# A change to a kernel

A Trainium2 kernel in raw Bass. Each change is traced through the code before it is run; then its result is given, and at the end why.

## The inputs

From the reference program:

~~~python
kernel_name = 'mk_adj_resnorm_d2_adj_r2_8f942a'
_drawn_inputs = setup_inputs
def setup_inputs(seed: int=0):
    np.random.seed(seed)
    _w = jnp.asarray
    def _rec_inputs():
        import jax
        import jax.numpy as jnp
        _gk = jax.random.key(seed)
        x = -0.000929 + 1 * jax.random.normal(jax.random.fold_in(_gk, 1), (8192, 128), jnp.float32)
        _a = jax.random.bernoulli(jax.random.fold_in(_gk, 2), 0.000244141, (8192, 8192))
        _a = jnp.logical_or(_a, jnp.swapaxes(_a, -1, -2))
        _a = jnp.logical_or(_a, jnp.eye(8192, dtype=bool))
        _af = _a.astype(jnp.float32)
        adj = _af
        return (x, adj)
    x, adj = _rec_inputs()
    def _L0_gnn_setup():
        import jax, jax.numpy as jnp
        import numpy as np
        N = 4096
        F_IN = 128
        H = 2
        DH = 64
        NEG = -1000000000.0
        key = jax.random.key(seed)
        k1, k2, k3, k4, k5 = jax.random.split(key, 5)
        node_features = jax.random.normal(k1, (N, F_IN), dtype=jnp.float32)
        adj = (jax.random.uniform(k2, (N, N)) < 32.0 / N).astype(jnp.float32)
        adj = jnp.maximum(adj, jnp.eye(N, dtype=jnp.float32))
        W = jax.random.normal(k3, (H, F_IN, DH), dtype=jnp.float32) * 0.1
        a_self = jax.random.normal(k4, (H, DH), dtype=jnp.float32) * 0.1
        a_neigh = jax.random.normal(k5, (H, DH), dtype=jnp.float32) * 0.1
        bias = jnp.zeros((H * DH,), dtype=jnp.float32)
        return {'node_features': node_features, 'adj_matrix': adj, 'W': W, 'a_self': a_self, 'a_neigh': a_neigh, 'bias': bias}
    _L0_gnn_all = _L0_gnn_setup()
    _L0_gnn_in = {k: v for k, v in _L0_gnn_all.items() if k in ('W', 'a_self', 'a_neigh', 'bias')}
    del _L0_gnn_all
    def _L1_gnn_setup():
        import jax, jax.numpy as jnp
        import numpy as np
        N, D = (4096, 128)
        EDGE_PROB = 0.005
        COS_EPS = 1e-08
        key = jax.random.key(seed)
        kx, ka = jax.random.split(key)
        x = jax.random.normal(kx, (N, D), dtype=jnp.float32)
        adj = (jax.random.uniform(ka, (N, N)) < EDGE_PROB).astype(jnp.float32)
        return {'t': jnp.float32(0.0), 'x': x, 'adj': adj, 'alpha': jnp.float32(0.5), 'beta': jnp.float32(1.0)}
    _L1_gnn_all = _L1_gnn_setup()
    _L1_gnn_in = {k: v for k, v in _L1_gnn_all.items() if k in ('t', 'alpha', 'beta')}
    del _L1_gnn_all
    return {'x': x, 'adj': adj, 'L0_gnn_W': _L0_gnn_in['W'], 'L0_gnn_a_self': _L0_gnn_in['a_self'], 'L0_gnn_a_neigh': _L0_gnn_in['a_neigh'], 'L0_gnn_bias': _L0_gnn_in['bias'], 'L1_gnn_t': _L1_gnn_in['t'], 'L1_gnn_alpha': _L1_gnn_in['alpha'], 'L1_gnn_beta': _L1_gnn_in['beta']}
def setup_inputs(seed=0):
    import zlib
    import numpy as np
    out = dict(_drawn_inputs(seed))
    spreads = {'L0_gnn_bias': (0.0, 0.1)}
    factors = {}
    for name, (base, spread) in spreads.items():
        noise = np.random.default_rng([zlib.crc32(name.encode()), seed]).standard_normal(out[name].shape)
        drawn = base * np.exp(spread * noise) if base else spread * noise
        out[name] = jnp.asarray(drawn.astype(out[name].dtype))
    for name, factor in factors.items():
        out[name] = (out[name] * factor).astype(out[name].dtype)
    return out
~~~

## The kernel

This version passes the check below. Parts that the changes do not touch are left out, as marked.

~~~python
from contextlib import ExitStack
import concourse.bass as bass
from concourse import mybir
from concourse.alu_op_type import AluOpType as ALU
ACT = mybir.ActivationFunctionType
F32 = mybir.dt.float32
F16 = mybir.dt.float16
I32 = mybir.dt.int32
U32 = mybir.dt.uint32
BF16 = mybir.dt.bfloat16
AX_X = mybir.AxisListType.X
RMAX = bass.bass_isa.ReduceOp.max
P = 128
# ... lines 14 to 16 left out
def graph_layers_kernel(nc, x, adj, W, a_self, a_neigh, bias, t_in, alpha, beta, out):
    N, D = x.shape
    H, _, DH = W.shape
    NT = N // P
    GB = 4
    GW = GB * P
    NG = N // GW
    CJ = 4
    RING = 4
    CYC = CJ * RING
    TURNS = NT // CYC
    WC = D + H
    VC = 3 * WC + 1
    XC = 2 * D + 2
    DC = 2 * D
    AC = DC + D + 1
# ... lines 33 to 36 left out
    QT = 4
    NQ = NT // QT
# ... lines 39 to 42 left out
    SLOTS = 16
    ROW = D + 2
    OWN_ABS, OWN_IS, OWN_LIST = ROW, ROW + 1, ROW + 2 + SLOTS
    OWN = OWN_LIST + SLOTS
    LISTED = OWN - ROW
    THIRDS = 3
    SIZES = (4, 8, SLOTS)
    PARTS = 16
    NDQ = 4
# ... lines 52 to 59 left out
    scratch_own = nc.dram_tensor("scratch_own", (N, OWN), F32, kind="Internal").ap()
# ... lines 61 to 63 left out
    with ExitStack() as ctx:
        def sb(name, shape, dt):
            return ctx.enter_context(nc.sbuf_tensor(name, shape, dt))
        def sem(name):
            return ctx.enter_context(nc.semaphore(name))
        psum = ctx.enter_context(nc.psum_tensor("psum", [P, 8, 512], F32))
        ring = sb("ring", [P, RING, CJ, GW], F32)
        ring_bf = ring[:].bitcast(BF16).rearrange("p r t (w e) -> p r t w e", e=2)
        nodes = sb("nodes", [P, NT, ROW], F32)
# ... lines 73 to 80 left out
        rows = [piece.rearrange("p (b s c) -> p b s c", b=QT, s=SLOTS) for piece in
# ... lines 82 to 92 left out
        order_i = carve(NT, I32)
        node_ix = carve(NT, I32)
# ... lines 95 to 101 left out
        G = wide[:].rearrange("p (t c) -> p t c", c=WC)
# ... lines 103 to 113 left out
        ones32 = wide[:, rest:rest + P]
        own = [ring[:].rearrange("p r t w -> p (r t w)")[:, i * QT * OWN:(i + 1) * QT * OWN].rearrange(
# ... lines 116 to 120 left out
        xT = edge
        ta = sb("ta", [P, GB, D], F32)
        tb = sb("tb", [P, GB, D], F32)
# ... lines 124 to 128 left out
        own_ix, store_ix = (u_flat[:, i * THIRDS * QT:(i + 1) * THIRDS * QT].bitcast(U32).rearrange(
            "p (h c) -> p h c", h=THIRDS) for i in range(2))
        quotient = u_flat[:, 2 * THIRDS * QT:3 * THIRDS * QT].rearrange("p (h c) -> p h c", h=THIRDS)
        ident = sb("ident", [P, P], F32)
        Wx = sb("Wx", [P, WC], F32)
        zeros = sb("zeros", [P, VC + 1], BF16)
        ones16 = sb("ones16", [P, P], F16)
        bias_bc = sb("bias_bc", [P, D], F32)
        total_bc = sb("total_bc", [P, D], F32)
        a_bc = bias_bc
        deg = sb("deg", [P, NT], F32)
        norm2 = sb("norm2", [P, NT], F32)
# ... lines 141 to 161 stand in the diff
        mhalf = sb("mhalf", [P, GB], F32)
        x_in = [sem(f"x_in{k}") for k in range(4)]
# ... lines 164 to 167 left out
        chunk_in = [sem(f"chunk_in{s}") for s in range(RING)]
# ... lines 169 to 172 left out
        xT_ps = sem("xT_ps")
        xT_sb = sem("xT_sb")
# ... lines 175 to 180 stand in the diff
        eh_ready = sem("eh_ready")
        part_hi = sem("part_hi")
        rest1 = sem("rest1")
        part_mid = sem("part_mid")
        table_ready = sem("table_ready")
        scal_ready = sem("scal_ready")
        scal_exp = sem("scal_exp")
        sums_ready = sem("sums_ready")
# ... lines 189 to 208 left out
        unit_ps = sem("unit_ps")
        unit_hi_ready = sem("unit_hi_ready")
        unit_ready = sem("unit_ready")
        dx_f32 = sem("dx_f32")
        dx_hi_ready = sem("dx_hi_ready")
        dx_ready = sem("dx_ready")
# ... lines 215 to 218 left out
        edge_ready = sem("edge_ready")
        hi_ready = sem("hi_ready")
        lo_ready = sem("lo_ready")
        split_free = sem("split_free")
        acc_ready = sem("acc_ready")
        diff_summed = sem("diff_summed")
        u_free = sem("u_free")
        att_copied = sem("att_copied")
        out_ready = sem("out_ready")
        stored = sem("stored")
        row_free = sem("row_free")
        dis_ready = sem("dis_ready")
        dve_chain = sem("dve_chain")
        dve_chain1 = sem("dve_chain1")
        wait_carrier = sem("wait_carrier")
        pool_wait_carrier = sem("pool_wait_carrier")
# ... lines 235 to 243 stand in the diff
        coef_ready = sem("coef_ready")
        diag_ready = sem("diag_ready")
# ... lines 246 to 251 left out
        g_out = sem("g_out")
        g_stored = [sem(f"g_stored{i}") for i in range(THIRDS)]
# ... lines 254 to 260 stand in the diff
                else:
                    with engine.If(taken > sizes[0]):
                        choose(sizes[1:])
                    with engine.Else():
# ... lines 265 to 269 left out
        def _(sp):
            sp.dma_start(Wx[:, 0:D].rearrange("p (h d) -> p h d", h=H),
                         W.rearrange("h f d -> f h d")).then_inc(w_in, 16)
            sp.dma_start(a_bc[:], a_neigh.rearrange("h d -> (h d)").partition_broadcast(P)).then_inc(a_in, 16)
            sp.dma_start(alpha_t, alpha.rearrange("a b -> (a b)").partition_broadcast(P)).then_inc(ab_in, 16)
            sp.dma_start(beta_t, beta.rearrange("a b -> (a b)").partition_broadcast(P)).then_inc(ab_in, 16)
            for k in range(4):
                sp.dma_start(nodes[:, k * (NT // 4):(k + 1) * (NT // 4), 0:D], x_quarters[k]).then_inc(x_in[k], 16)
            sp.wait_ge(wx_ready, 1)
            sp.dma_start(bias_bc[:], bias.partition_broadcast(P)).then_inc(bias_in, 16)
            def load_chunks(layer):
                with sp.Fori(0, NG) as g:
                    with sp.Fori(0, TURNS) as turn:
                        for s in range(RING):
                            sp.wait_ge(chunk_free, layer * NG * TURNS * RING + (g * TURNS + turn) * RING + s + 1)
# ... lines 285 to 292 stand in the diff
                    for third in range(THIRDS):
                        sp.wait_ge(g_stored[third], (q3 + 1) * QT * 16)
                        sp.sem_inc(g_out_free, 1)
                sp.wait_ge(g_stored[0], (NQ // THIRDS + 1) * QT * 16)
                sp.sem_inc(g_out_free, 1)
            sp.nop()
        @block.gpsimd
        def _(pool):
# ... lines 301 to 303 left out
            pool.memset(ident[:], 0.0).then_inc(consts, 1)
            pool.wait_ge(consts, 4)
            pool.affine_select(out=ident[:], in_=ident[:], compare_op=ALU.not_equal, fill=1.0, base=0,
                               pattern=[[-1, P]], channel_multiplier=1).then_inc(consts, 1)
            pool.memset(bits[:], 0.0).then_inc(consts, 1)
            for r in range(BITS):
                pool.wait_ge(consts, 6 + r)
# ... lines 311 to 318 stand in the diff
                pool.tensor_tensor(rstd, var, mhalf[:, 0:GB], ALU.pow).then_inc(rstd_ready, 1)
# ... lines 320 to 332 stand in the diff
                        pool.wait_ge(unit_ps, q2 * 2 + 1)
                        pool.tensor_tensor(unit_f[b], nodes[:, tiles, 0:D],
                                           rnorm[:, tiles].unsqueeze(2).broadcast_to([P, QT, D]),
                                           ALU.mult).then_inc(unit_f32, 1)
                with pool.Fori(0, NG) as g:
# ... lines 338 to 340 left out
                    pool.dma_start(out_groups[g], tb[:]).then_inc(stored, 16)
                    pool.wait_ge(stored, g * 16 + 16)
# ... lines 343 to 373 stand in the diff
                def store(q, third):
                    pool.wait_ge(g_out, q + 1)
                    pool.sem_inc(pool_wait_carrier, 1)
                    for b in range(QT):
# ... lines 378 to 418 stand in the diff
                act.activation(V[:, tiles, WC:2 * WC], G[:, tiles, :], ACT.Copy).then_inc(part_mid, 1)
            with act.Fori(0, NG) as g:
                tiles = bass.ds(g * GB, GB)
                act.wait_ge(sums_ready, g + 1)
                act.wait_ge(words_used, g + 1)
                for b in range(GB):
                    act.activation(words[:, b, 0:NW], psum[:, GB + b, 0:NW], ACT.Copy).then_inc(words_free, 1)
                act.wait_ge(elu_in, g + 1)
                act.activation(tb[:], tb[:], ACT.Exp).then_inc(elu_exp, 1)
                act.wait_ge(rows_ready, g + 1)
                act.dma_start(scratch_groups[g], nodes[:, tiles, :]).then_inc(rows_stored, 16)
                act.dma_start(own_groups[g][:, :, 0:ROW], nodes[:, tiles, :]).then_inc(rows_stored, 16)
# ... lines 431 to 437 stand in the diff
                               scale=beta_scale).then_inc(score_exp, 1)
            with act.If(dense > 0):
                with act.Fori(0, NQ) as q:
                    tiles = bass.ds(q * QT, QT)
                    act.activation(xsplit[:, tiles, 0:D], nodes[:, tiles, 0:D], ACT.Copy,
                                   scale=SPLIT).then_inc(x1_hi, 1)
                with act.Fori(0, NQ // 2) as q2:
                    for b in range(2):
# ... lines 446 to 449 left out
                        act.wait_ge(unit_ps, q + 2)
# ... lines 451 to 453 left out
                with act.Fori(0, NG) as g:
                    with act.Fori(0, TURNS) as turn:
                        base = act.snap((g * TURNS + turn) * CYC)
                        for k in range(CYC):
                            exp_scores((k + 1) % SB, base + k + 1)
                            act.wait_ge(edge_ready, base + k + 2)
                            act.wait_ge(split_free, base + k + 1)
                            act.activation(edge_hi[:, k % NH, :], edge[:, k % NE, :], ACT.Copy).then_inc(hi_ready, 1)
                    act.wait_ge(diff_summed, g + 2)
                    act.wait_ge(u_free, g + 1)
                    act.activation(u[:, :, 0:D + 1], acc[:, :, DC:AC], ACT.Copy).then_inc(att_copied, 1)
            with act.Else():
                def near_weights(q, third, size):
# ... lines 467 to 470 left out
                    for d in range(PARTS):
                        act.wait_ge(diag_used, q * PARTS + d + 1)
                        for k in range(QT * size // PARTS):
                            b, s = divmod(d * (QT * size // PARTS) + k, size)
                            last = act.activation(diag[d % NDQ][:, k, :], ident[:], ACT.Copy,
                                                  scale=coef[third][:, b, 1 + s:2 + s])
                        last.then_inc(diag_ready, 1)
# ... lines 478 to 483 left out
        def _(pe):
            pe.sem_inc(chunk_free, RING)
            pe.sem_inc(sums_free, GB)
            pe.sem_inc(words_free, GB)
            pe.sem_inc(diag_used, NDQ)
            pe.sem_inc(near_read, THIRDS)
# ... lines 490 to 507 stand in the diff
                    pe.wait_ge(xT_sb, q2 * 2 + b + 1)
# ... lines 509 to 523 stand in the diff
                            pe.wait_ge(sums_free, g * GB + b + 1)
                            pe.wait_ge(words_free, g * GB + b + 1)
# ... lines 526 to 544 stand in the diff
                sweep(0, D, True)
                with pe.Fori(0, NQ) as q:
                    for t in range(QT):
                        for part in (0, D + 1):
                            nc.tensor.matmul(psum[:, 0, 0:D], ones16[:], xsplit[:, q * QT + t, part:part + D],
                                             start=False, stop=False, skip_group_check=True)
                sweep(0, D, False).then_inc(total_ps, 1)
                with pe.Fori(0, NQ // 2) as q2:
                    pe.wait_ge(unit_ready, q2 * 2 + 1)
                    for b in range(2):
                        pe.wait_ge(unit_f32, q2 * 2 + b + 1)
                        for t in range(QT):
                            last = nc.tensor.transpose(psum[:, GB + b, t * P:(t + 1) * P], unit_f[b][:, t, :], ident[:])
                        last.then_inc(unit_ps, 1)
                pe.wait_ge(unit_ready, NQ + 1)
                pe.wait_ge(dx_ready, NQ + 1)
                pe.wait_ge(total_read, 1)
                def scores(bank, tile, group):
# ... lines 563 to 566 left out
                    nc.tensor.matmul(psum[:, GB + bank, :], lo_j, hi_i, start=False, stop=True).then_inc(score_ps, 1)
                for n in range(AHEAD):
                    scores(n, n, 0)
                with pe.Fori(0, NG) as g:
# ... lines 571 to 574 left out
                    with pe.Fori(0, TURNS) as turn:
# ... lines 576 to 578 left out
                        for s in range(RING):
                            pe.wait_ge(chunk_in[s], (g * TURNS + turn + NG * TURNS + 1) * 16)
                            for t in range(CJ):
                                k = s * CJ + t
                                pe.wait_ge(edge_ready, base + k + 1)
# ... lines 584 to 591 left out
                                pe.wait_ge(lo_ready, base + k + 2)
                                for b in range(GB):
                                    w_hi = edge_hi[:, k % NH, b * P:(b + 1) * P]
                                    w_lo = edge_lo[:, k % NH, b * P:(b + 1) * P]
                                    first = nc.tensor.matmul(psum[:, b, DC:AC], w_hi, xsplit[:, j, 0:D + 1],
                                                             start=False, stop=False, skip_group_check=True)
                                    if t == CJ - 1 and b == 0:
                                        first.then_inc(chunk_free, 1)
                                    nc.tensor.matmul(psum[:, b, DC:DC + D], w_hi, xsplit[:, j, D + 1:2 * D + 1],
                                                     start=False, stop=False, skip_group_check=True)
                                    last = nc.tensor.matmul(psum[:, b, DC:AC], w_lo, xsplit[:, j, 0:D + 1],
                                                            start=False, stop=False, skip_group_check=True)
                                last.then_inc(split_free, 1)
                    for b in range(GB):
# ... lines 606 to 612 stand in the diff
                        nc.tensor.matmul(psum[:, 7, 0:D], ones32, nodes[:, q * QT + t, 0:D],
                                         start=False, stop=False, skip_group_check=True)
                sweep(7, D, False).then_inc(total32_ps, 1)
                pe.wait_ge(total32_read, 1)
                def near_sums(q, third, size):
                    pe.wait_ge(near_read, q + 1)
                    for d in range(PARTS):
                        pe.wait_ge(diag_ready, q * PARTS + d + 1)
                        for k in range(QT * size // PARTS):
                            b, s = divmod(d * (QT * size // PARTS) + k, size)
                            last = nc.tensor.matmul(psum[:, third, b * D:(b + 1) * D], diag[d % NDQ][:, k, :],
                                                    rows[third][:, b, s, 0:D], start=s == 0, stop=s == size - 1)
                        last.then_inc(diag_used, 1)
# ... lines 626 to 631 left out
        def _(dve):
# ... lines 633 to 644 left out
            def settled():
                dve.sem_inc(wait_carrier, 1)
            link = Chain(dve_chain)
            def per_tile(ap):
                return ap.unsqueeze(2).broadcast_to([P, GB, D])
# ... lines 650 to 655 stand in the diff
            dve.wait_ge(a_in, 16)
            link(v.tensor_tensor(ta[:, 0, :], Wx[:, 0:D], a_bc[:], ALU.mult))
            v.tensor_reduce(Wx[:, D:WC], ta[:, 0, :].rearrange("p (h d) -> p h d", h=H), AX_X,
                            ALU.add).then_inc(wx_ready, 1)
            dve.wait_ge(ab_in, 32)
            link(v.tensor_scalar(neg_beta, beta_t, -1.0, None, ALU.mult))
            v.tensor_scalar(beta_scale, beta_t, 1.0 / (SPLIT * SPLIT), None, ALU.mult)
            v.tensor_tensor(neg_abs, beta_t, neg_beta, ALU.min).then_inc(scal_ready, 1)
# ... lines 664 to 692 stand in the diff
            v.tensor_scalar(sig_s, sig, 1.0 / SPLIT, None, ALU.mult)
            v.tensor_scalar(neg_sig, sig, -1.0, None, ALU.mult)
            link(v.tensor_scalar(n_c0, c0, float(N), None, ALU.mult))
            FIRST = link.n
            def centre(y, link, done):
# ... lines 698 to 702 left out
                v.tensor_scalar(var, ss, 1.0 / D, LN_EPS, ALU.mult, ALU.add).then_inc(done, 1)
            def quotient_and_norm(g, tiles):
                dve.wait_ge(sums_ready, g + 1)
                v.tensor_scalar(counts_deg(tiles), psum[:, 0:GB, 3 * WC], 1.0, None, ALU.mult)
                for b in range(GB):
                    v.tensor_reduce(u[:, b, :], psum[:, b, 0:3 * WC].rearrange("p (k c) -> p c k", k=3), AX_X,
                                    ALU.add).then_inc(sums_free, 1)
# ... lines 710 to 716 left out
                v.tensor_scalar(tb[:], ta[:], 0.0, None, ALU.min).then_inc(elu_in, 1)
# ... lines 718 to 776 left out
            def dense_layer():
# ... lines 778 to 808 left out
                with dve.Fori(0, NG) as g:
                    with dve.Fori(0, TURNS) as turn:
# ... lines 811 to 821 left out
                        for k in range(CYC):
# ... lines 823 to 825 left out
                            v.tensor_tensor(edge_lo[:, k % NH, :], edge[:, k % NE, :], edge_hi[:, k % NH, :],
                                            ALU.subtract).then_inc(lo_ready, 1)
# ... lines 828 to 830 left out
                    v.tensor_reduce(ta[:], acc[:, :, 0:DC].rearrange("p b (k c) -> p b c k", k=2), AX_X,
                                    ALU.add).then_inc(diff_summed, 1)
                    dve.wait_ge(att_copied, g + 2)
# ... lines 834 to 837 left out
                    dve.wait_ge(row_free, g + 1)
                    v.tensor_tensor(tb[:], u[:, :, 0:D], all_tiles(total_bc[:]), ALU.add).then_inc(u_free, 1)
                    dve.wait_ge(u_free, g + 2)
                    link1(v.tensor_tensor(tb[:], tb[:], per_tile(nn), ALU.mult))
                    dve.wait_ge(diff_summed, g + 2)
                    link1(v.tensor_tensor(ta[:], ta[:], per_tile(mean), ALU.mult))
                    link1(v.tensor_tensor(ta[:], ta[:], tb[:], ALU.add))
                    link1(v.scalar_tensor_tensor(out=tc[:], in0=nodes[:, tiles, 0:D], scalar=neg_sig, in1=ta[:],
                                                op0=ALU.mult, op1=ALU.add))
                    centre(tc[:], link1, var_ready)
                    dve.wait_ge(rstd_ready, g + NG + 1)
                    v.tensor_tensor(tb[:], ta[:], per_tile(rstd), ALU.mult).then_inc(out_ready, 1)
# ... lines 850 to 857 stand in the diff
                    for b in range(QT):
                        near(v.tensor_tensor(prod[b % 2][:, 0:size, :], near_rows[:, b, 0:size, 0:D],
                                             mine[:, b, 0:D].unsqueeze(1).broadcast_to([P, size, D]), ALU.mult))
                        ins = v.tensor_reduce(cosine[:, b, 1:size + 1], prod[b % 2][:, 0:size, :], AX_X, ALU.add)
# ... lines 862 to 869 left out
                    taken = mine[:, :, OWN_IS:OWN_IS + size + 1]
# ... lines 871 to 888 left out
                def weigh(q, third, base):
                    reach = dve.value_load(due_i[0:1, bass.ds(q, 1)], min_val=16 * QT,
                                           max_val=16 * QT * SLOTS * (NQ // THIRDS + 1))
                    def quad(size):
                        dve.wait_ge(gathered[third], reach)
                        coefficients(q, third, base, size)
                    by_size(dve, q, quad)
                def finish(q, third, base):
# ... lines 897 to 903 left out
                    v.tensor_tensor(tc[:], ta[:], sums, ALU.add).then_inc(near_read, 1)
                    dve.wait_ge(near_read, q + THIRDS + 1)
                    centre(tc[:], near, g_var)
                    dve.wait_ge(g_out_free, q + 1)
                    v.tensor_copy(store_ix[:, third, :], node_ix[:, bass.ds(q * QT, QT)].bitcast(U32))
# ... lines 909 to 917 stand in the diff
                LINKS_AB = LINKS_A + LINKS_B
                weigh(0, 0, 0)
                with dve.Fori(0, NQ // THIRDS) as q3:
                    for third in range(THIRDS):
                        q = q3 * THIRDS + third
                        base = dve.snap(q * LINKS_AB + LINKS_A)
                        next_own((q + THIRDS) % NQ, third)
                        weigh(q + 1, (third + 1) % THIRDS, base)
# ... lines 926 to 931 stand in the diff
                tiles = bass.ds(g * GB, GB)
                link.start(dve.snap(g * LINKS0 + FIRST))
# ... lines 934 to 938 left out
                                ALU.min).then_inc(rows_ready, 1)
# ... lines 940 to 949 stand in the diff
                link(v.max(out=order[:, k:k + 8], in_=counts[:]))
                if k + 8 < NT:
                    link(v.match_replace(out=counts[:], in_to_replace=order[:, k:k + 8], in_values=counts[:],
                                         imm_value=0.0))
# ... lines 954 to 977 stand in the diff
                gathered_layer()
            dve.nop()
# ... lines 980 to 998 left out
~~~

## The check

Each version is built for the chip and then run in the instruction-level simulator with its race detector on. The run must end, and the outputs must be finite and agree with the reference within bounds. A version can fail by a data race, a semaphore race, a deadlock, NaN or inf, wrong values, a read of memory that it has not written, or a refusal by the build. The simulator fills memory that was never written with NaN and refuses most reads of bytes that still belong to an earlier tile.

## Change 1, to the kernel above

~~~diff
--- before.py
+++ after.py
@@ -141,21 +141,22 @@
         node_id = sb("node_id", [P, NT], F32)
         bits = sb("bits", [P, WPT], BF16)
         counts = sb("counts", [P, NT], F32)
-        longest = sb("longest", [P, NQ + 1], F32)
-        most = sb("most", [P, NQ + 1], F32)
-        steps = sb("steps", [P, NQ + 1], I32)
+        longest = sb("longest", [P, NT + 1], F32)
+        most = psum[:, 7, 0:NT + 1]
+        steps = sb("steps", [P, NT + 1], I32)
         due = sb("due", [P, NT], F32)
         due_i = sb("due_i", [P, NT], I32)
         degree = sb("degree", [P, NT], F32)
         node_q = sb("node_q", [P, GB], F32)
         sm = sb("sm", [P, 40], F32)
-        shorts = sm[:, 38:39]
+        peak = sm[:, 38:39]
         smax, negmax = sm[:, 0:H], sm[:, 2:2 + H]
         alpha_t, beta_t = sm[:, 4:5], sm[:, 5:6]
         neg_beta, neg_abs, c0 = sm[:, 6:7], sm[:, 7:8], sm[:, 8:9]
         beta_scale, sig, neg_sig, n_c0, sig_s = sm[:, 9:10], sm[:, 10:11], sm[:, 11:12], sm[:, 12:13], sm[:, 13:14]
         mean, ss, var, rstd, nn = (sm[:, 16 + 4 * i:20 + 4 * i] for i in range(5))
-        gmax = sm[:, 36:36 + H]
+        ones_k = ta[:, 1, :]
+        peaks = tb[:, 0, :]
         dx_f = (ta, tb)
         unit_f = (tc[:], u[:, :, 0:D])
         rden = sb("rden", [P, GB, H], F32)
@@ -175,6 +176,9 @@
         h_ps = sem("h_ps")
         h_sb = sem("h_sb")
         smax_ready = sem("smax_ready")
+        smax_turned = sem("smax_turned")
+        peaks_ready = sem("peaks_ready")
+        counts_turned = sem("counts_turned")
         gmax_ready = sem("gmax_ready")
         negmax_ready = sem("negmax_ready")
         e_ready = sem("e_ready")
@@ -235,9 +239,9 @@
         counted = sem("counted")
         counts_max = sem("counts_max")
         chosen = sem("chosen")
-        gather_start = sem("gather_start")
         gathered = [sem(f"gathered{i}") for i in range(THIRDS)]
-        own_in = [sem(f"own_in{b}") for b in range(QT)]
+        own_in = [[sem(f"own_in{i}_{b}") for b in range(QT)] for i in range(THIRDS)]
+        rows_clear = sem("rows_clear")
         own_ix_ready = sem("own_ix_ready")
         cos_ready = sem("cos_ready")
         cos_exp = sem("cos_exp")
@@ -254,7 +258,7 @@
         g_out_free = sem("g_out_free")
         acc = psum[:, 0:GB, :]
         def by_size(engine, q, quad):
-            taken = engine.value_load(steps[0:1, bass.ds(q, 1)], min_val=1, max_val=SLOTS)
+            taken = engine.value_load(steps[0:1, bass.ds(q * QT, 1)], min_val=1, max_val=SLOTS)
             def choose(sizes):
                 if len(sizes) == 1:
                     quad(sizes[0])
@@ -285,8 +289,10 @@
                             sp.dma_start(ring[:, s], adj_chunks[g, turn * RING + s]).then_inc(chunk_in[s], 16)
             load_chunks(0)
             sp.wait_ge(chosen, 1)
-            dense = sp.value_load(steps[0:1, NQ:NQ + 1], min_val=0, max_val=1)
+            dense = sp.value_load(steps[0:1, NT:NT + 1], min_val=0, max_val=1)
             with sp.If(dense > 0):
+                for b in range(THIRDS * QT):
+                    sp.wait_ge(own_in[b // QT][b % QT], 16)
                 load_chunks(1)
             with sp.Else():
                 with sp.Fori(0, NQ // THIRDS) as q3:
@@ -311,8 +317,6 @@
                 pool.affine_select(out=bits[:], in_=bits[:], compare_op=ALU.not_equal, fill=float(2 ** r), base=-r,
                                    pattern=[[-BITS, WPT]], channel_multiplier=1).then_inc(consts, 1)
             pool.iota(due_i[:], pattern=[[P, NT]], base=1, channel_multiplier=1).then_inc(ids_ready, 1)
-            pool.wait_ge(smax_ready, 1)
-            pool.partition_all_reduce(gmax, smax, P, RMAX).then_inc(gmax_ready, 1)
             with pool.Fori(0, NG) as g:
                 tiles = bass.ds(g * GB, GB)
                 pool.wait_ge(var_ready, g + 1)
@@ -320,13 +324,25 @@
                 pool.tensor_tensor(dis[:, tiles], deg[:, tiles], mhalf[:, 0:GB], ALU.pow).then_inc(dis_ready, 1)
                 pool.wait_ge(norm_in, g + 1)
                 pool.tensor_tensor(rnorm[:, tiles], norm2[:, tiles], mhalf[:, 0:GB], ALU.pow).then_inc(norm_pow, 1)
-            pool.wait_ge(counted, 1)
-            pool.partition_all_reduce(most[:], longest[:], P, RMAX).then_inc(counts_max, 1)
+            for third in range(2):
+                pool.memset(rows[third][:, :, 1:, :], 0.0).then_inc(rows_clear, 1)
+            pool.wait_ge(rows_clear, 2)
+            def gather_own(q, third):
+                pool.wait_ge(own_ix_ready, q + 1)
+                pool.sem_inc(pool_wait_carrier, 1)
+                for b in range(QT):
+                    pool.indirect_dma_start(
+                        own[third][:, b, :], None, scratch_own,
+                        bass.IndirectOffsetOnAxis(ap=own_ix[:, third, b:b + 1], axis=0)).then_inc(own_in[third][b], 16)
             pool.wait_ge(rows_stored, 2 * 16 * NG)
             pool.wait_ge(lists_stored, 16 * NG + 1)
+            for q in range(THIRDS):
+                gather_own(q, q)
             pool.wait_ge(chosen, 1)
-            dense = pool.value_load(steps[0:1, NQ:NQ + 1], min_val=0, max_val=1)
+            dense = pool.value_load(steps[0:1, NT:NT + 1], min_val=0, max_val=1)
             with pool.If(dense > 0):
+                for b in range(THIRDS * QT):
+                    pool.wait_ge(own_in[b // QT][b % QT], 16)
                 with pool.Fori(0, NQ // 2) as q2:
                     for b in range(2):
                         tiles = bass.ds((q2 * 2 + b) * QT, QT)
@@ -343,31 +359,21 @@
                     pool.sem_inc(row_free, 1)
                 pool.wait_ge(stored, 16 * NG)
             with pool.Else():
-                def gather(q, third):
-                    pool.wait_ge(own_ix_ready, q + 1)
-                    pool.sem_inc(pool_wait_carrier, 1)
+                def gather(q, third, turn):
                     for b in range(QT):
-                        pool.indirect_dma_start(
-                            own[third][:, b, :], None, scratch_own,
-                            bass.IndirectOffsetOnAxis(ap=own_ix[:, third, b:b + 1], axis=0),
-                            ).then_inc(own_in[b], 16)
-                    def take(s):
-                        for b in range(QT):
-                            if s == 0:
-                                pool.wait_ge(own_in[b], (q + 1) * 16)
-                                pool.sem_inc(pool_wait_carrier, 1)
+                        def take_from(s):
                             pool.indirect_dma_start(
                                 rows[third][:, b, s, :], None, scratch,
                                 bass.IndirectOffsetOnAxis(ap=own[third][:, b, OWN_LIST + s:OWN_LIST + s + 1].bitcast(U32),
-                                                          axis=0),
-                                ).then_inc(gathered[third], 16)
-                    def take_from(s, taken):
-                        take(s)
-                        if s + 1 < SLOTS:
-                            with pool.If(taken > s + 1):
-                                take_from(s + 1, taken)
-                    take_from(0, pool.value_load(steps[0:1, bass.ds(q, 1)], min_val=1, max_val=SLOTS))
-                    pool.nop()
+                                                          axis=0)).then_inc(gathered[third], 16)
+                            if s + 1 < SLOTS:
+                                with pool.If(taken > s + 1):
+                                    take_from(s + 1)
+                        taken = pool.value_load(steps[0:1, bass.ds(q * QT + b, 1)], min_val=1, max_val=SLOTS)
+                        pool.wait_ge(own_in[third][b], (turn + 1) * 16)
+                        pool.sem_inc(pool_wait_carrier, 1)
+                        take_from(0)
+                        pool.nop()
                 def near_pow(q):
                     pool.wait_ge(g_var, q + 1)
                     pool.tensor_tensor(rstd, var, mhalf[:, 0:GB], ALU.pow).then_inc(g_rstd, 1)
@@ -378,41 +384,42 @@
                         pool.indirect_dma_start(
                             out, bass.IndirectOffsetOnAxis(ap=store_ix[:, third, b:b + 1], axis=0),
                             result[third][:, b, :], None).then_inc(g_stored[third], 16)
-                def pool_step(q, third):
+                def pool_step(q, third, turn):
                     near_pow(q)
-                    gather(q + THIRDS, third)
+                    gather_own(q + THIRDS, third)
+                    gather(q + THIRDS, third, turn)
                     store(q, third)
-                pool.wait_ge(gather_start, 1)
-                gather(0, 0)
-                gather(1, 1)
+                gather(0, 0, 0)
+                gather(1, 1, 0)
                 pool.wait_ge(total32_ps, 1)
-                gather(2, 2)
+                gather(2, 2, 0)
                 STEADY = (NQ - THIRDS) // THIRDS
                 with pool.Fori(0, STEADY) as q3:
                     for third in range(THIRDS):
-                        pool_step(q3 * THIRDS + third, third)
+                        pool_step(q3 * THIRDS + third, third, q3 + 1)
                 for q in range(STEADY * THIRDS, NQ):
                     if q + THIRDS < NQ:
-                        pool_step(q, q % THIRDS)
+                        pool_step(q, q % THIRDS, q // THIRDS + 1)
                     else:
                         near_pow(q)
                         store(q, q % THIRDS)
             pool.nop()
         @block.scalar
         def _(act):
-            with act.Fori(0, NQ // 2) as q2:
-                act.wait_ge(h_ps, q2 * 2 + 1)
-                for b in range(2):
-                    act.wait_ge(xT_ps, q2 * 2 + b + 1)
-                    act.activation(xT[:, b, :], psum[:, b, :], ACT.Copy).then_inc(xT_sb, 1)
+            with act.Fori(0, NQ // 4) as q4:
+                for k in range(2):
+                    act.wait_ge(h_ps, q4 * 4 + k * 2 + 1)
+                    for b in range(2):
+                        act.wait_ge(xT_ps, q4 * 4 + k * 2 + b + 1)
+                        act.activation(xT[:, k * 2 + b, :], psum[:, k * 6 + b, :], ACT.Copy).then_inc(xT_sb, 1)
             act.wait_ge(scal_ready, 1)
             act.activation(c0, neg_abs, ACT.Exp).then_inc(scal_exp, 1)
             act.activation(sig, alpha_t, ACT.Exp, scale=-1.0).then_inc(scal_exp, 1)
             act.wait_ge(negmax_ready, 1)
             for h in range(H):
                 act.activation(G[:, :, D + h], G[:, :, D + h], ACT.Exp, bias=negmax[:, h:h + 1]).then_inc(e_ready, 1)
-            for k in range(TURNS):
-                tiles = slice(k * CYC, (k + 1) * CYC)
+            for k in range(NT // CJ):
+                tiles = slice(k * CJ, (k + 1) * CJ)
                 act.wait_ge(eh_ready, k + 1)
                 act.activation(V[:, tiles, 0:WC], G[:, tiles, :], ACT.Copy).then_inc(part_hi, 1)
                 act.wait_ge(rest1, k + 1)
@@ -431,7 +438,7 @@
                 act.wait_ge(lists_ready, g + 1)
                 act.dma_start(own_groups[g][:, :, ROW:OWN], lists).then_inc(lists_stored, 16)
             act.wait_ge(chosen, 1)
-            dense = act.value_load(steps[0:1, NQ:NQ + 1], min_val=0, max_val=1)
+            dense = act.value_load(steps[0:1, NT:NT + 1], min_val=0, max_val=1)
             def exp_scores(bank, n):
                 act.wait_ge(score_ps, n + 1)
                 act.activation(psum[:, GB + bank, :], psum[:, GB + bank, :], ACT.Exp, bias=neg_abs,
@@ -490,18 +497,23 @@
             pe.sem_inc(g_out_free, THIRDS)
             pe.sem_inc(lists_stored, 1)
             pe.sem_inc(split_free, NH)
-            for start in (h_ps, unit_ps, unit_ready, dx_ready, diff_summed, att_copied, edge_ready, lo_ready, row_free,
+            pe.sem_inc(h_ps, 3)
+            for start in (unit_ps, unit_ready, dx_ready, diff_summed, att_copied, edge_ready, lo_ready, row_free,
                           words_used):
                 pe.sem_inc(start, 1)
             pe.wait_ge(consts, 6 + BITS)
             pe.wait_ge(wx_ready, 1)
-            for q2 in range(NQ // 2):
+            def turn_x(q2):
                 pe.wait_ge(x_in[q2 // 2], 16)
                 for b in range(2):
                     for t in range(QT):
-                        last = nc.tensor.transpose(psum[:, b, t * P:(t + 1) * P], nodes[:, (q2 * 2 + b) * QT + t, 0:D],
-                                                   ident[:])
+                        last = nc.tensor.transpose(psum[:, q2 % 2 * 6 + b, t * P:(t + 1) * P],
+                                                   nodes[:, (q2 * 2 + b) * QT + t, 0:D], ident[:])
                     last.then_inc(xT_ps, 1)
+            turn_x(0)
+            for q2 in range(NQ // 2):
+                if q2 + 1 < NQ // 2:
+                    turn_x(q2 + 1)
                 if q2:
                     pe.wait_ge(h_sb, q2 * 2)
                 for b in range(2):
@@ -509,15 +521,21 @@
                     for t in range(QT):
                         c = (t % 2) * 256
                         last = nc.tensor.matmul(psum[:, 2 + 2 * b + t // 2, c:c + WC],
-                                                xT[:, b, t * P:(t + 1) * P], Wx[:], start=True, stop=True)
+                                                xT[:, q2 % 2 * 2 + b, t * P:(t + 1) * P], Wx[:], start=True, stop=True)
                     last.then_inc(h_ps, 1)
             pe.wait_ge(h_sb, NQ)
+            def turn_and_spread(columns, n, turned, spread, done):
+                nc.tensor.transpose(psum[0:n, 6, 0:P], columns, ident[:]).then_inc(turned, 1)
+                pe.wait_ge(peaks_ready, spread)
+                nc.tensor.matmul(psum[:, 7, 0:n], ones_k[0:n, :], peaks[0:n, 0:n], start=True, stop=True).then_inc(done, 1)
+            pe.wait_ge(smax_ready, 1)
+            turn_and_spread(smax, H, smax_turned, 1, gmax_ready)
             def sweep(bank, cols, first):
                 return nc.tensor.matmul(psum[:, bank, 0:cols], zeros[:, 0:P], zeros[:, 0:cols],
                                         start=first, stop=not first, skip_group_check=True)
-            def neighbour_sums(g, turn, first):
-                pe.wait_ge(table_ready, turn + 1)
+            def neighbour_sums(g, turn, first, end):
                 for s in range(RING):
+                    pe.wait_ge(table_ready, turn * RING + s + 1)
                     pe.wait_ge(chunk_in[s], (g * TURNS + turn + 1) * 16)
                     for b in range(GB):
                         if first and s == 0:
@@ -526,19 +544,21 @@
                         for t in range(CJ):
                             adj_ji = ring_bf[:, s, t, b * P:(b + 1) * P, 1]
                             nc.tensor.matmul(psum[:, b, 0:VC], adj_ji, V[:, turn * CYC + s * CJ + t, 0:VC],
-                                             start=first and s == 0 and t == 0, stop=False, skip_group_check=True)
+                                             start=first and s == 0 and t == 0,
+                                             stop=end and s == RING - 1 and t == CJ - 1, skip_group_check=True)
                             last = nc.tensor.matmul(psum[:, GB + b, bass.ds((turn * CYC + s * CJ + t) * WPT, WPT)],
                                                     adj_ji, bits[:], start=True, stop=True, skip_group_check=True)
                     last.then_inc(chunk_free, 1)
             with pe.Fori(0, NG) as g:
-                neighbour_sums(g, 0, True)
-                with pe.Fori(1, TURNS) as turn:
-                    neighbour_sums(g, turn, False)
-                for b in range(GB):
-                    last = sweep(b, VC, False)
-                last.then_inc(sums_ready, 1)
+                neighbour_sums(g, 0, True, False)
+                with pe.Fori(1, TURNS - 1) as turn:
+                    neighbour_sums(g, turn, False, False)
+                neighbour_sums(g, TURNS - 1, False, True)
+                sweep(0, 1, False).then_inc(sums_ready, 1)
+            pe.wait_ge(counted, 1)
+            turn_and_spread(longest[:], NT + 1, counts_turned, 2, counts_max)
             pe.wait_ge(chosen, 1)
-            dense = pe.value_load(steps[0:1, NQ:NQ + 1], min_val=0, max_val=1)
+            dense = pe.value_load(steps[0:1, NT:NT + 1], min_val=0, max_val=1)
             with pe.If(dense > 0):
                 pe.wait_ge(x1_lo, NG)
                 pe.wait_ge(sums_free, NG * GB + GB)
@@ -606,7 +626,6 @@
                         last = sweep(b, AC, False)
                     last.then_inc(acc_ready, 1)
             with pe.Else():
-                pe.wait_ge(gather_start, 1)
                 sweep(7, D, True)
                 with pe.Fori(0, NQ) as q:
                     for t in range(QT):
@@ -650,6 +669,7 @@
             def all_tiles(ap):
                 return ap.unsqueeze(1).broadcast_to([P, GB, D])
             v.memset(V[:, :, 3 * WC], 1.0)
+            link(v.memset(ones_k, 1.0))
             dve.wait_ge(ids_ready, 1)
             v.tensor_copy(node_id[:], due_i[:])
             dve.wait_ge(w_in, 16)
@@ -664,29 +684,36 @@
             with dve.Fori(0, NQ // 2) as q2:
                 for b in range(2):
                     q = q2 * 2 + b
-                    dve.wait_ge(h_ps, q + 2)
+                    dve.wait_ge(h_ps, q + 4)
                     h_quad = psum[:, 2 + 2 * b:4 + 2 * b, :].rearrange("p k (t c) -> p (k t) c", c=256)
                     v.tensor_copy(G[:, bass.ds(q * QT, QT), :], h_quad[:, :, 0:WC]).then_inc(h_sb, 1)
             dve.wait_ge(h_sb, NQ)
             v.tensor_reduce(smax, G[:, :, D:WC].rearrange("p t h -> p h t"), AX_X, ALU.max).then_inc(smax_ready, 1)
+            def over_partitions(n, turned):
+                dve.wait_ge(turned, 1)
+                link(v.tensor_reduce(peak[0:n], psum[0:n, 6, 0:P], AX_X, ALU.max))
+                v.tensor_scalar(peaks[0:n, 0:n], ident[0:n, 0:n], peak[0:n], None, ALU.mult).then_inc(peaks_ready, 1)
+            over_partitions(H, smax_turned)
             dve.wait_ge(gmax_ready, 1)
-            v.tensor_scalar(negmax, gmax, -1.0, None, ALU.mult).then_inc(negmax_ready, 1)
+            v.tensor_scalar(negmax, psum[:, 7, 0:H], -1.0, None, ALU.mult).then_inc(negmax_ready, 1)
             dve.wait_ge(e_ready, H)
             def times_e(k):
-                tiles = slice(k * CYC, (k + 1) * CYC)
+                tiles = slice(k * CJ, (k + 1) * CJ)
                 h_view = G[:, tiles, 0:D].rearrange("p t (h d) -> p t h d", h=H)
-                v.tensor_tensor(h_view, h_view, G[:, tiles, D:WC].unsqueeze(3).broadcast_to([P, CYC, H, DH]),
+                v.tensor_tensor(h_view, h_view, G[:, tiles, D:WC].unsqueeze(3).broadcast_to([P, CJ, H, DH]),
                                 ALU.mult).then_inc(eh_ready, 1)
             times_e(0)
-            for k in range(TURNS):
-                tiles = slice(k * CYC, (k + 1) * CYC)
-                if k + 1 < TURNS:
+            for k in range(NT // CJ):
+                tiles = slice(k * CJ, (k + 1) * CJ)
+                if k + 1 < NT // CJ:
                     times_e(k + 1)
                 dve.wait_ge(part_hi, k + 1)
                 v.tensor_tensor(G[:, tiles, :], G[:, tiles, :], V[:, tiles, 0:WC], ALU.subtract).then_inc(rest1, 1)
                 dve.wait_ge(part_mid, k + 1)
                 v.tensor_tensor(V[:, tiles, 2 * WC:3 * WC], G[:, tiles, :], V[:, tiles, WC:2 * WC],
                                 ALU.subtract).then_inc(table_ready, 1)
+            dve.wait_ge(table_ready, NT // CJ)
+            link(v.memset(ones32, 1.0))
             dve.wait_ge(scal_exp, 2)
             link(v.tensor_scalar(sig, sig, 1.0, None, ALU.add))
             link(v.reciprocal(sig, sig))
@@ -850,8 +877,6 @@
                     assert link1.n == LINKS1, link1.n
             def gathered_layer():
                 near = Chain(dve_chain1)
-                def next_own(q, third):
-                    v.tensor_copy(own_ix[:, third, :], node_ix[:, bass.ds(q * QT, QT)].bitcast(U32)).then_inc(own_ix_ready, 1)
                 def coefficients(q, third, base, size):
                     near.start(base)
                     near_rows, mine, all_slots = rows[third], own[third], slice(0, size + 1)
@@ -909,9 +934,6 @@
                     dve.wait_ge(g_rstd, q + 1)
                     v.tensor_tensor(result[third], ta[:], per_tile(rstd), ALU.mult).then_inc(g_out, 1)
                     assert near.n == LINKS_B, near.n
-                v.memset(ones32, 1.0).then_inc(gather_start, 1)
-                for q in range(THIRDS):
-                    next_own(q, q)
                 dve.wait_ge(total32_ps, 1)
                 v.tensor_scalar(total_bc[:], psum[:, 7, 0:D], c0, None, ALU.mult).then_inc(total32_read, 1)
                 dve.wait_ge(total32_read, 1)
@@ -926,6 +948,8 @@
                         finish(q, third, base + LINKS_A)
                 dve.wait_ge(g_out, NQ - 1)
                 finish(NQ - 1, 0, (NQ - 1) * LINKS_AB + LINKS_A)
+            def next_own(q, third):
+                v.tensor_copy(own_ix[:, third, :], node_ix[:, bass.ds(q * QT, QT)].bitcast(U32)).then_inc(own_ix_ready, 1)
             dve.wait_ge(bias_in, 16)
             v.memset(lists[:, :, 1], 1.0)
             with dve.Fori(0, NG) as g:
@@ -940,10 +964,11 @@
                 dve.wait_ge(rows_ready, g + 1)
                 list_neighbours(g, tiles)
                 assert link.n == LINKS0, link.n
+            link(v.memset(ones_k, 1.0))
             link.start(NG * LINKS0 + FIRST)
             link(v.scalar_tensor_tensor(out=due[:], in0=counts[:], scalar=1.0, in1=degree[:], op0=ALU.add,
                                         op1=ALU.not_equal))
-            v.tensor_reduce(longest[:, NQ:NQ + 1], due[:], AX_X, ALU.max)
+            v.tensor_reduce(longest[:, NT:NT + 1], due[:], AX_X, ALU.max)
             link(v.scalar_tensor_tensor(out=counts[:], in0=counts[:], scalar=float(N), in1=node_id[:], op0=ALU.mult,
                                         op1=ALU.add))
             for k in range(0, NT, 8):
@@ -954,24 +979,22 @@
             link(v.tensor_scalar(order_i, order, -1.0, None, ALU.add))
             v.tensor_scalar(node_ix, order_i, N - 1, None, ALU.bitwise_and)
             link(v.tensor_scalar(order_i, order_i, N.bit_length() - 1, None, ALU.logical_shift_right))
-            v.tensor_copy(longest[:, 0:NQ], order_i.rearrange("p (q t) -> p q t", t=QT)[:, :, 0]).then_inc(counted, 1)
+            v.tensor_copy(longest[:, 0:NT], order_i).then_inc(counted, 1)
+            for q in range(THIRDS):
+                next_own(q, q)
+            over_partitions(NT + 1, counts_turned)
             dve.wait_ge(counts_max, 1)
-            link(v.tensor_scalar(due[:, 0:NQ], most[:, 0:NQ], 1.0, None, ALU.max))
-            first = due[:, 0:THIRDS]
-            link(v.memset(first, float(SIZES[0])))
-            for small, large in zip(SIZES, SIZES[1:]):
-                link(v.tensor_scalar(longest[:, 0:THIRDS], most[:, 0:THIRDS], float(small), float(large - small),
-                                     ALU.is_gt, ALU.mult))
-                link(v.tensor_tensor(first, first, longest[:, 0:THIRDS], ALU.add))
-            v.tensor_copy(steps[:, 0:NQ], due[:, 0:NQ])
-            v.memset(steps[:, NQ:NQ + 1], 1)
-            link(v.tensor_scalar(due[:, 0:NQ], due[:, 0:NQ], 16.0 * QT, None, ALU.mult))
+            link(v.tensor_scalar(due[:], most[:, 0:NT], 1.0, None, ALU.max))
+            v.tensor_copy(steps[:, 0:NT], due[:])
+            v.tensor_copy(steps[:, NT:NT + 1], most[:, NT:NT + 1])
+            link(v.tensor_reduce(counts[:, 0:NQ], due[:].rearrange("p (q t) -> p q t", t=QT), AX_X, ALU.add))
+            link(v.tensor_scalar(counts[:, 0:NQ], counts[:, 0:NQ], 16.0, None, ALU.mult))
             for q in range(THIRDS, NQ, THIRDS):
                 end = min(q + THIRDS, NQ)
-                link(v.tensor_tensor(due[:, q:end], due[:, q:end], due[:, q - THIRDS:end - THIRDS], ALU.add))
-            v.tensor_copy(due_i[:], due[:]).then_inc(chosen, 1)
+                link(v.tensor_tensor(counts[:, q:end], counts[:, q:end], counts[:, q - THIRDS:end - THIRDS], ALU.add))
+            v.tensor_copy(due_i[:, 0:NQ], counts[:, 0:NQ]).then_inc(chosen, 1)
             dve.wait_ge(chosen, 1)
-            dense = dve.value_load(steps[0:1, NQ:NQ + 1], min_val=0, max_val=1)
+            dense = dve.value_load(steps[0:1, NT:NT + 1], min_val=0, max_val=1)
             with dve.If(dense > 0):
                 dense_layer()
             with dve.Else():
~~~

### Trace

1. Hunks in order, with N=8192, D=128, H=2, NT=64, NG=16, TURNS=4, NQ=16, WC=130, VC=391.
 - Declarations: `longest` and `steps` become 65 columns, `most` becomes PSUM bank 7, `peak` is column 38 of `sm`, `ones_k = ta[:, 1, :]`, `peaks = tb[:, 0, :]`.
 - Semaphores: `smax_turned`, `peaks_ready`, `counts_turned`, `rows_clear` and per-third `own_in` are added; `gather_start` goes.
 - `by_size` indexes `q * QT`; sync reads `dense` at column 64 and, when dense, waits on `own_in` before reloading the ring.
 - GpSimd: both partition reductions go; a clear of `rows[0]` and `rows[1]`, an early `gather_own`, and per-tile gather counts come.
 - ScalarE: xT alternates over banks 0, 1, 6, 7; the table is built in 16 pieces.
 - TensorE: `turn_x` runs one trip ahead; `turn_and_spread` uses banks 6 and 7; `sums_ready` comes from a one-column sweep; `table_ready` is waited per slot.
 - VectorE: `memset(ones_k)` occurs twice, `over_partitions` twice, `ones32` moves earlier, and the selection tail is rewritten.

2. The xT pipeline. `h_ps` starts at 3. ScalarE waits 1 and 3 on the first trip, and 5 and 7 on the second. The value 5 means two real quads of matmuls are done, so `xT[:, 0:2]` has been read; 7 means four are done, which frees `xT[:, 2:4]`. VectorE waits `q + 4`, so q=0 needs the first real increment and q=15 waits 19 = 3+16. At q2=1 TensorE runs `turn_x(2)` into banks 0 and 1; at q2=0 it had already waited `xT_sb` 1 and 2, so those banks had been read. Trip q2=7 has no further turn. `x_in[q2 // 2]` runs 0 to 3. Matmul banks 2 to 5 stay disjoint. This closes on `pe.wait_ge(xT_sb, q2 * 2 + b + 1)`.

3. The first cross-partition maximum. `smax_ready` gates `transpose(psum[0:2, 6, 0:P], smax, ident)`; VectorE waits `smax_turned`, reduces to `peak[0:2]`, links, and writes `peaks[0:2, 0:2]`. TensorE waits `peaks_ready` 1 and multiplies ones[2,128] by the diagonal into bank 7. `ones_k` was set first on VectorE with a link, before `peaks_ready`. Bank 6 held xT, whose last copy TensorE waited for at q2=7. VectorE may read PSUM, and the only tensor input of `negmax` there is bank 7. Closed.

4. Table pieces. `range(NT // CJ)` gives 16 pieces of 4 tiles; `table_ready` reaches 16. TensorE waits `turn * RING + s + 1`: 1 to 4 on turn 0 and 13 to 16 on turn 3, matching the tiles `turn * CYC + s * CJ + t`. `ones32`, carved from `wide`, is set after `wait_ge(table_ready, 16)`, when the table build has finished with `G`. Any other view of that slice is defined in left-out lines.

5. Does `sweep(0, 1, False)` signal banks 1 to 3 too early? The Trainium skill's TensorE page says matmuls complete in program order, so the increment on this last matmul follows every bank's sums. Closed.

6. Early `gather_own`. `own` takes 3·4·164 = 1968 floats from the start of the ring, inside slot 0 of 2048 floats. The gathers wait for `rows_stored` and `lists_stored`, downstream of the last `sums_ready`, so slot 0 has been consumed. In the dense arm sync waits all twelve `own_in` before reloading. `own_ix` lies in `u_flat`, written after the sums loop; GpSimd also waits `own_in` before writing `unit_f`. In the gathered arm the turn counts are 1 for the first three quads, then `q3 + 2`, one increment of 16 per reuse. This closes as far as printed.

7. Clearing `rows[0]` and `rows[1]`: the storage behind the pieces is left out. The memsets follow GpSimd's g=15 trip, which waits `norm_in`. The printed lines settle no more.

8. The VectorE chain around the end of the sums loop. Each trip runs `link.start(dve.snap(g * LINKS0 + FIRST))` and ends in `assert link.n == LINKS0`, so `start` sets a base and zeroes `n`, and one linked instruction adds one to `dve_chain`. The body of `Chain` is left out, but `FIRST = link.n` and these asserts fix that counting. `FIRST` is taken after the early `memset(ones_k)`, the first `over_partitions` link, and the `ones32` link, so it includes those. After 16 trips the semaphore stands at 16·LINKS0 + FIRST; call it C.

9. The new line after the loop is `link(v.memset(ones_k, 1.0))`, and it is followed by `link.start(NG * LINKS0 + FIRST)`. The memset raises `dve_chain` to C+1. Its own wait, from the last trip's base, is for 15·LINKS0 + FIRST + LINKS0 + 1 = C+1. Then `start` sets the base back to C with `n` zero, although the semaphore is already C+1. Is the extra increment compensated anywhere? `FIRST` was fixed before the loop and `LINKS0` is per trip, so neither covers it.

10. The next linked instruction writes `due[:]` from `counts` and `degree`; its increment will take the semaphore to C+2, but its link waits for C+1. That value is already present, so the wait passes at once. The next line is `v.tensor_reduce(longest[:, NT:NT + 1], due[:], AX_X, ALU.max)`, which reads `due`. No other wait stands between them. The skill's VectorE page states that consecutive VectorE operations with no semaphore do not make a read after write safe, and that its pipeline drain is no visibility fence. So the write and read of `due` are unordered.

11. The lag persists. The linked write of `counts` waits for C+2, which the write of `due` supplies; then `v.max` reads `counts` with that write possibly unfinished. Each later `link` waits for the instruction before the one it should cover. In the second `over_partitions`, `peak[0:65]` is likewise read as a scalar by the next instruction without its own completion being awaited.

12. Remaining places. Counts spread over K=65 rows into 65 columns of bank 7, within a bank. TensorE reaches it after `counted`, and the gathered arm's `sweep(7, D, True)` comes after `chosen`. `steps[:, NT]` now carries the computed flag in place of a constant 1, so either arm can be taken. Sorted order makes `q * QT` the largest tile, so `by_size` matches it. The increments due are 16 times the sum of four tile counts, as issued by `gather`.

13. Ranking. Steps 2 to 6 close and step 7 stays unseen. The chain offset in steps 9 and 10 is reached on every schedule, before either layer arm is chosen. Its waits are met by increments of one in-order engine, so the fault is an unordered access, not an ambiguous wait. The forecast is a data race on `due` between the `scalar_tensor_tensor` and the `tensor_reduce` after it.

Verdict before the run: it fails with a data race (chance of passing: 8 in 100).

### Result

The version failed with a data race.

~~~text
RaceCondition: Single-core race (core 0)
READ(due) without proper synchronization with prior op WRITE(due) which is DVE instruction #1397, but this READ is only synchronized with DVE instructions through #1396.
Prior Instruction I-9533 : DVE TensorScalarPtr wait:S[dve_chain]>=R[DVE_tmp_9530] out=[dt.float32@due_set:[[64, 128], [1, 64]]] in=[dt.float32@counts_set:[[64, 128], [1, 64]], 1, dt.float32@degree_set:[[64, 128], [1, 64]]] op0=AluOpType.add reverse0=False op1=AluOpType.not_equal reverse1=False apply_transpose=False is_tensor_scalar_addr=False is_scalar_tensor_tensor=True is_tensor_tensor_scan=False negate_second_output=False  update:S[dve_chain]++1
Current Instruction I-9535 : DVE TensorReduce wait:S[dve_chain]>=841 out=[dt.float32@longest_set+64:[[65, 128], [1, 1]]] in=[dt.float32@due_set:[[64, 128], [1, 64]]] op=AluOpType.max axis=AxisListType.X 
~~~

## Trying a fix

Steps 8 to 10 found this fault. The `TensorReduce` I-9535 reads `due` after waiting only for `dve_chain` >= 841, the count that `link(v.memset(ones_k, 1.0))` supplies before `link.start`; the write of `due`, I-9533, brings 842. The chain must be restarted before the memset.

~~~diff
--- before.py
+++ after.py
@@ -965,6 +965,6 @@
                 list_neighbours(g, tiles)
                 assert link.n == LINKS0, link.n
+            link.start(NG * LINKS0 + FIRST)
             link(v.memset(ones_k, 1.0))
-            link.start(NG * LINKS0 + FIRST)
             link(v.scalar_tensor_tensor(out=due[:], in0=counts[:], scalar=1.0, in1=degree[:], op0=ALU.add,
                                         op1=ALU.not_equal))
~~~

With base 840 set first, the memset accounts for 841 and the write of `due` for 842, so the reduction waits for that write. Every later link, the one on `peak` included, moves up with it. The count of increments is unchanged. The remaining risk is a second fault that this one hid: the storage behind `rows` and `ones32` is left out, and the per-tile gathers may leave slots of `rows[2]` unwritten. Chance of passing: 77 in 100.

The patched version passed the check.

The pass confirms that restarting the chain first cures the fault; the patched version was not run on a chip. "The chain must be restarted before the memset" is too strong: leaving the memset unlinked would also make the counts agree. The patch gives up nothing of the change, and no other printed place shows the slip. The pass bears out neither worry about `rows`, whose storage is left out, and does not test the layer arm not taken.

## Why change 1 failed

The deciding rule is that a VectorE read after a VectorE write, with no explicit drain between them, needs a semaphore wait that covers the write. It comes from the Trainium skill's page on VectorE, which reports stale reads on trn2. In the passing kernel nothing linked stood between the loop and `start`, so the base agreed with the semaphore. A chip is exposed too (not run).

The trace in hindsight. Steps 8 to 10 decided it and hold: the printed wait matches the C+1 of step 10, and the register wait on I-9533 matches step 9. Step 8 inferred the body of `Chain` from the asserts, and the message bears it out. Step 11's further hazards, on `counts` and `peak`, follow from the same lag and go with the repair; the run stopped before showing them. Step 7's storage behind `rows` rested on left-out lines, as did step 4 for any other view of the `ones32` slice. The failing run settles neither, and the check raised no complaint about them in the patched version.

To carry over. When a linked instruction is added next to a chain's `start` with an absolute base, recount the semaphore at that point: an increment before the reset that the base does not include makes every later wait one short.
